# A change to a kernel

A Trainium2 kernel in raw Bass. Each change is traced through the code before it is run; then its result is given, and at the end why.

## The inputs

From the reference program:

~~~python
kernel_name = 'mk_xattn_ffn_d1_seqx_r4_aa7a8a'
~~~

The reference program's inputs, by name, type and shape:

~~~text
x: float32 [4, 512, 512]
ctx_2048: float32 [4, 512, 512]
L0_xattn_ln_w: float32 [512]
L0_xattn_ln_b: float32 [512]
L0_xattn_wq: float32 [2048, 512]
L0_xattn_wq_scale: float32 []
L0_xattn_q_in_scale: float32 [512]
L0_xattn_wqx: float32 [2048, 512]
L0_xattn_wqx_scale: float32 []
L0_xattn_qx_in_scale: float32 [512]
L0_xattn_wk: float32 [1024, 512]
L0_xattn_wk_scale: float32 []
L0_xattn_k_in_scale: float32 [512]
L0_xattn_wv: float32 [1024, 512]
L0_xattn_wv_scale: float32 []
L0_xattn_v_in_scale: float32 [512]
L0_xattn_w_kv_x: float32 [2048, 512]
L0_xattn_qln_w: float32 [128]
L0_xattn_qln_b: float32 [128]
L0_xattn_kln_w: float32 [128]
L0_xattn_kln_b: float32 [128]
L0_xattn_qxln_w: float32 [128]
L0_xattn_qxln_b: float32 [128]
L0_xattn_kxln_w: float32 [128]
L0_xattn_kxln_b: float32 [128]
L0_xattn_wproj: float32 [512, 4096]
L0_xattn_proj_w_scale: float32 []
L0_xattn_proj_in_scale: float32 []
L0_xattn_proj_smooth: float32 [4096]
L0_ffn_wq_gate: int32 [1408, 512]
L0_ffn_s_gate: float32 [1408]
L0_ffn_wq_up: int32 [1408, 512]
L0_ffn_s_up: float32 [1408]
L0_ffn_wq_down: int32 [512, 1408]
L0_ffn_s_down: float32 [512]
~~~

## The kernel

This version passes the check below. Parts that the changes do not touch are left out, as marked.

~~~python
import itertools
from contextlib import ExitStack
import numpy as np
import concourse.bass as bass
from concourse import mybir
F32 = mybir.dt.float32
BF16 = mybir.dt.bfloat16
I16 = mybir.dt.int16
I32 = mybir.dt.int32
ALU = mybir.AluOpType
ACT = mybir.ActivationFunctionType
AX_X = mybir.AxisListType.X
P = 128
B, T, DM = 4, 512, 512
NTOK = B * T
G, D = 8, 128
HPG = 2
NH = G * HPG
CH = DM // P
TT = T // P
# ... lines 21 to 23 left out
GW = 8 * D
WP_HALF = 2 * NH // 2
HEADS = 2 * HPG
UNITS = HEADS * TT
# ... lines 28 to 31 left out
EXPONENT = 0x7F80
MIN_BINADE = 2.0 ** -6
KEEP4 = 24.0
MAX_BINADE = 256.0
PP_BUFS = 4
PT_BUFS = 4
FREE = 1
# ... lines 39 to 47 left out
def block_kernel(nc, x, ctx_t, w_group, w_proj, w_ffn, cols, s_down, out):
# ... lines 49 to 54 left out
    smooth_dram = nc.dram_tensor("inverse_smooth", (G, HEADS * D), F32, kind="Internal").ap()
    stack = ExitStack()
    with stack:
        def sb(name, shape, dt):
            return stack.enter_context(nc.sbuf_tensor(name, shape, dt))
        def psum(name):
            return stack.enter_context(nc.psum_tensor(name, [P, 512], F32))
        def sem(name):
            return stack.enter_context(nc.semaphore(name))
        wide = sb("wide", [P, 65536], BF16)
        local = sb("local", [P, 38720], BF16)
        v_hi = sb("v_hi", [P, 2, 2, TT, D + 2], BF16)
        rsmooth = sb("rsmooth", [P, 2 * HEADS * D], F32)
        inv_smooth = sb("inv_smooth", [P, G * HEADS], F32)
        ln_scale = sb("ln_scale", [P, SETS * CH], F32)
# ... lines 70 to 75 stand in the diff
        pscale = sb("pscale", [P, 1], F32)
        centre = sb("centre", [P, 8], F32)
        minus_half = sb("minus_half", [P, TT], F32)
        stats = sb("stats", [P, TT, 6], F32)
        moments = sb("moments", [P, TT, 2], F32)
        spread = sb("spread", [P, TT], F32)
        neg_mean = sb("neg_mean", [P, TT], F32)
        rstd = sb("rstd", [P, TT], F32)
        shift = sb("shift", [P, TT], F32)
        w_sum = sb("w_sum", [P, 8], F32)
        w_mean = sb("w_mean", [P, 8], F32)
        w_shift = sb("w_shift", [P, 2 * 8], F32)
        wcentre = sb("wcentre", [P, CH * 8], F32)
        neg_max = sb("neg_max", [P, 4], F32)
        r_sum = sb("r_sum", [P, 4], F32)
        sq_sum = sb("sq_sum", [P, 2, 4], F32)
        head_rstd = sb("head_rstd", [P, 2, 4], F32)
        warm = sb("warm", [P, 1], F32)
        class Carve:
            def __init__(self, region):
                self.region, self.at = region, 0
            def __call__(self, shape, dt):
                n = int(np.prod(shape)) * (2 if dt in (F32, I32) else 1)
# ... lines 99 to 113 left out
        carve = Carve(wide)
# ... lines 115 to 126 left out
        carve = home(0)
# ... lines 128 to 131 left out
        carve = home(2 * RB)
# ... lines 133 to 144 left out
        carve = Carve(local)
        carve.at = 2 * 2 * 2 * 3 * T + 2 * 2 * TT * D
        z2 = carve([TT, DM], F32)
        mag = carve([SETS * 2 * T], BF16)
        ctx_raw = carve([CH, T], F32)
        rscale = mag[:, 0:2 * SETS * CH].bitcast(F32)
        carve = Carve(local)
        qk_hi = carve([2, 2, 3, T], BF16)
        qk_lo = carve([2, 2, 3, T], BF16)
        v_lo = carve([2, 2, TT, D], BF16)
# ... lines 155 to 161 stand in the diff
        heads_n = carve([2, T], BF16)
        heads_t = carve([HEADS, T], BF16)
        sq = carve([3, D + 2], F32)
        qk_full = carve([2, T], F32)
        carve = Carve(local)
        x1 = carve([2 * TT * DM], F32)
        z3 = carve([TT, DM], F32)
        y_out = carve([2, DM], F32)
        sdown = carve([DM], F32)
        h_hi = carve([HC, T], BF16)
        h_lo = carve([HC, T], BF16)
        zt_hi = carve([CH, T], BF16)
        zt_lo = carve([CH, T], BF16)
        ps_s = [psum(f"ps_s{i}") for i in range(2)]
        ps_pj = [psum(f"ps_pj{i}") for i in range(2)]
        ps_qt = psum("ps_qt")
# ... lines 178 to 183 stand in the diff
        OUT_BANKS = [*EARLY_BANKS, ps_s[1]]
        START_BANKS = [*ps_pj, *ps_s]
        def raw(c):
            return w_raw[:, bass.ds((c % 2) * GW, GW)]
        waited_act = sem("waited_act")
        waited_dve = sem("waited_dve")
        waited_sp = sem("waited_sp")
        smooth_in = sem("smooth_in")
        smooth_inverted = sem("smooth_inverted")
        smooth_out = sem("smooth_out")
        cols_in = sem("cols_in")
        ident_zero = sem("ident_zero")
        ones_set = sem("ones_set")
        const_ready = sem("const_ready")
# ... lines 198 to 222 left out
        vhi_done = sem("vhi_done")
        vlo_done = sem("vlo_done")
        red_done = sem("red_done")
        rstd_done = sem("rstd_done")
        qn_done = sem("qn_done")
        qt_done = sem("qt_done")
        full_done = sem("full_done")
        qklo_done = sem("qklo_done")
        s_done = sem("s_done")
        max_done = sem("max_done")
# ... lines 233 to 240 stand in the diff
        mag_done = sem("mag_done")
        total_done = sem("total_done")
        clipped = sem("clipped")
        heads_done = sem("heads_done")
        heads_stored = sem("heads_stored")
        cast_out = [sem(f"cast_out{i}") for i in range(WP_CASTS + FFN_CASTS)]
        offset_done = sem("offset_done")
        tail_in = [sem(f"tail_in{i}") for i in range(2)]
        heads_piece = [sem(f"heads_piece{i}") for i in range(2)]
        early_in = [sem(f"early_in{i}") for i in range(G)]
# ... lines 251 to 285 left out
        SLOTS = B * UNITS
        GROUP_TILES = B * TILES
        GROUP_HEADS = B * HEADS
        MAX_LAG, EXP_LAG, LO_LAG, TURN_LAG = 1, 1, 1, 3
        PV_LAG, Y_LAG, HEAD_LAG, STORE_LAG = 5, 6, 10, 12
# ... lines 291 to 293 left out
        QUANT_LAG, QUANT_END_LAG = 6, 9
        SCALE_CUTS = (0, 1, 4, 5, 7)
        FIRST_PREP = {"sums": (6, 16, 26, 37), "scale0": (8, 18, 28, 38), "scale1": (9, 19, 29, 39),
                      "scale2": (10, 20, 31, 41), "scale3": (11, 21, 32, 42), "hi0": (12, 22, 33, 43),
                      "hi1": (13, 23, 34, 44), "lo": (14, 24, 36, 46)}
        PREP = {"sums": 3, "scale0": 6, "scale1": 7, "scale2": 10, "scale3": 11, "hi0": 14, "hi1": 14, "lo": 15}
        PREP_BASE = (-20, -4, 12, 28)
        EARLY_LOADS, HALF_STEP = 2, 2
        LOAD_BASE = (-32, -16, 0, 16)
# ... lines 303 to 308 stand in the diff
        OUT_FIRST = HEADS_FIRST + 2
        NEXT_HEADS, NEXT_CLIP = SLOTS + 3, SLOTS + 7
        SUM_SLOTS = (SLOTS + 6, SLOTS + 6, SLOTS + 8)
        NEXT_CUTS = (0, 22, 26, G * HEADS)
        EARLY_TILES, OUT_PAIR, DRAIN_STEP, THIRD_LAG = 3, HEADS // 2, 16, 4
        X_FIRST, X_DONE = WP_PIECES, WP_PIECES + TT
        GU_DONE = X_DONE + CH * 2 * HID // GW
        LAST_AT = SLOTS * (G - 1)
        TAIL_AT = [LAST_AT - SLOTS + 52 + 2 * n for n in range(WP_PIECES // 2)]
        TAIL_AT += [LAST_AT + 4 + 19 * n // 10 for n in range(GU_DONE - WP_PIECES // 2)]
        TAIL_AT += [LAST_AT + SLOTS + 6 + n for n in range(WD_PIECES)]
# ... lines 320 to 330 left out
        def slots(last):
            return range(SLOTS + (TAIL if last else 0))
        def unit_at(slot, lag, first):
            u = slot - lag
            return [u] if u < SLOTS and (u >= 0 or not first) else []
        def head_at(slot, lag, first):
            u = slot - lag - (TT - 1)
            return [u // TT] if u % TT == 0 and u < SLOTS and (u >= 0 or not first) else []
# ... lines 339 to 346 left out
        def prep_at(g, slot, step):
            at = SLOTS * g + slot
            found = [CH + c for c in range(CH) if at == FIRST_PREP[step][c]]
            return found + [CH * t + c for t in range(2, G) for c in range(CH)
                            if at == SLOTS * (t - 1) + PREP_BASE[c] + PREP[step]]
        def load_at(n):
            return FIRST_LOADS.get(n, SLOTS * (n // CH - 1) + LOAD_BASE[n % CH])
# ... lines 354 to 364 left out
        def smooth_rows_of(group_index, head):
            return rsmooth[:, bass.ds((group_index % 2) * (HEADS * D) + head * D, D)]
# ... lines 367 to 392 left out
        def _(sp):
            for first in (w_loaded, heads_stored, *out_stored):
                sp.sem_inc(first, 16 * FREE)
# ... lines 396 to 400 left out
            def load_weights(c):
                if c >= 2:
                    sp.wait_ge(w_loaded, 16 * (c - 1 + FREE))
# ... lines 404 to 424 left out
            sp.dma_start(rsmooth[:, 0:HEADS * D], smooth_dram[0].partition_broadcast(P)).then_inc(smooth_in, 16)
# ... lines 426 to 447 left out
            def load_heads(p):
                if p == 0:
                    sp.wait_ge(proj_done, GROUP_TILES * G)
                    sp.wait_ge(heads_stored, 16 * (GROUP_HEADS * (G - 1) + HEADS + FREE))
                if p >= 2:
                    sp.wait_ge(heads_piece[p % 2], 16 * (p // 2))
                h = p % 2 * OUT_PAIR
                sp.dma_start(heads_in[:, p // 2, h:h + OUT_PAIR].rearrange("p h t -> p (h t)"),
                             heads_dram[0, p // 2][:, h * T:(h + OUT_PAIR) * T]).then_inc(heads_piece[p % 2], 16)
            def load_next_heads(half):
                if half == 0:
                    sp.wait_ge(heads_stored, 16 * (GROUP_HEADS * (G - 1) + 2 * HEADS + FREE))
                for i in range(G // 2):
                    q = half * (G // 2) + i
                    sp.dma_start(early_heads[:, q], heads_dram[1, q].rearrange("p (h t) -> p h t", h=HEADS)[:, :, 0:P])\
# ... lines 463 to 476 stand in the diff
                    if SLOTS * g + slot in TAIL_AT:
                        tail_load(TAIL_AT.index(SLOTS * g + slot))
                    if last and HEADS_FIRST <= slot < HEADS_FIRST + HEADS_PIECES:
                        load_heads(slot - HEADS_FIRST)
                    if last and NEXT_HEADS <= slot < NEXT_HEADS + 2:
                        load_next_heads(slot - NEXT_HEADS)
                    if slot == SMOOTH_SLOT and not last:
# ... lines 484 to 499 stand in the diff
                        sp.dma_start(dst, heads_t[:, h]).then_inc(heads_stored, 16)
            for g in range(G):
                group(g, g == 0, g == G - 1)
            sp.wait_ge(heads_done, B * HEADS * G)
            sp.dma_start(sdown[:], s_down).then_inc(sdown_in, 16)
            def store(b, tt):
                sp.wait_ge(out_ready, TT * b + tt + 1)
                dst = out_tiles[b, tt] if isinstance(b, int) else out_tiles[bass.ds(b, 1), tt].rearrange("o p d -> (o p) d")
                sp.dma_start(dst, y_out[:, tt % 2]).then_inc(out_stored[tt % 2], 16)
            sp.wait_ge(heads_stored, 16 * (GROUP_HEADS * G + FREE))
# ... lines 510 to 512 left out
                             heads_dram[bass.ds(b, 1)].rearrange("o g p n -> p (o g) n")).then_inc(heads_back, 16)
                sp.wait_ge(x1_done, TT * b)
                sp.dma_start(x_res[:], x_tiles[bass.ds(b, 1)].rearrange("o p t d -> (o p) t d")).then_inc(x_back, 16)
                for tt in range(TT):
                    store(b - 1, tt)
            for tt in range(TT):
                store(B - 1, tt)
            for stored in out_stored:
                sp.wait_ge(stored, 16 * (B * TT // 2 + FREE))
        @block.tensor
# ... lines 523 to 528 stand in the diff
                    pe.wait_ge(ln_z, b + 1)
                if n >= len(IN_BANKS):
                    pe.wait_ge(in_scaled, n + 1 - len(IN_BANKS))
                for tt in range(TT):
                    last = tr(IN_BANKS[n % len(IN_BANKS)][:, tt * P:(tt + 1) * P], z2[:, tt, c * P:(c + 1) * P], ident[:])
                last.then_inc(zt_done, 1)
            for b in range(B - 1):
                for c in range(CH):
                    turn_in(b, c)
            def w_at(par, part, c, at, n):
                start = part * PART + c * GW + at
                return w_par(par, start, n)
            def project(b, i, half, par, t):
# ... lines 542 to 549 left out
                cross = i >= TT
                jobs = []
                if not cross:
# ... lines 553 to 559 left out
                for at, n, terms in (jobs[:1] if half == 0 else jobs[1:]):
                    for k, (lhs, c, part) in enumerate(terms):
                        last = mm(dst[:, at:at + n], lhs, w_at(par, part, c, cross * 512 + at, n),
# ... lines 563 to 565 left out
            def out_matmul(bank, tt, f):
                last = mm(bank[:], heads_in[:, f // HEADS, f % HEADS, tt * P:(tt + 1) * P], wp_rows(f, 1)[:, 0],
# ... lines 568 to 570 left out
            def turn_qk(q, j, n, tiles):
# ... lines 572 to 575 left out
                for i in range(TT):
                    last = tr(ps_qt[:, i * P:(i + 1) * P], qn[:, q % 2 * TT + i, h * D:(h + 1) * D], ident[:])
# ... lines 578 to 581 left out
                if i == TT:
                    pe.wait_ge(ctx_lo_done, 1)
                for half in range(2):
                    project(0, i, half, 0, i)
                for c in {TT + 1: (0,), TT + 2: (1, 2)}.get(i, ()):
                    turn_in(B - 1, c)
            turn_qk(0, 0, 0, TT)
            turn_in(B - 1, CH - 1)
            turn_qk(0, 1, 1, TT)
            turn_qk(0, 2, 2, TT)
# ... lines 592 to 609 stand in the diff
                        turns = GROUP_TURNS * g + 3 * (2 * b + cross)
                        if qt == 0:
                            pe.wait_ge(qklo_done, turns + 1)
                            pe.wait_ge(full_done, turns + 2 + hh)
                        if not first or u >= 2:
                            pe.wait_ge(exp_done, SLOTS * g + u - 1)
                        qs = slice(qt * P, (qt + 1) * P)
                        q_h, q_l = qk_hi[:, b % 2, cross, hh, qs], qk_lo[:, b % 2, cross, hh, qs]
                        k_h, k_l = qk_hi[:, b % 2, cross, 2], qk_lo[:, b % 2, cross, 2]
                        mm(ps_s[u % 2][:], q_h, k_h, start=True, stop=False)
                        mm(ps_s[u % 2][:], q_h, k_l, start=False, stop=False)
# ... lines 621 to 626 stand in the diff
                        if tt == 0 and f == 0:
                            for landed, count in tail_waits(WP_PIECES):
                                pe.wait_ge(landed, count)
                            pe.wait_ge(qn_done, GROUP_TILES * G)
                        if tt == 2 and f == 0:
                            pe.wait_ge(full_done, GROUP_TURNS * G)
                        if tt == 0 and f % OUT_PAIR == 0:
                            pe.wait_ge(clipped, f // OUT_PAIR + 1)
                        if tt == EARLY_TILES and f == 0:
                            pe.wait_ge(exp_done, SLOTS * G)
                        out_matmul(OUT_BANKS[tt], tt, f)
                    k, half = slot // 2, slot % 2
                    if k < (GROUP_TILES - TILES if last else GROUP_TILES):
                        b, i = k // TILES, k % TILES
                        if k == GROUP_TILES - TILES and half == 0:
                            pe.wait_ge(w_ready, CH * g + 2 * CH + W_FREE)
                        if first and b + 1 < B and i == 0 and half == 0:
                            pe.wait_ge(xq_done, pieces_until(b + 1))
# ... lines 645 to 652 stand in the diff
                for f in range(*NEXT_CUTS[part:part + 2]):
                    last = mm(ps_s[0][:], early_heads[:, f // HEADS, f % HEADS], wp_rows(f, 1)[:, 0],
                              start=(f == 0), stop=(f == G * HEADS - 1))
                if part == len(NEXT_CUTS) - 2:
                    last.then_inc(pj_done, 1)
            def out_projection(b, done=0):
                pe.wait_ge(clipped, HEADS_PIECES + b)
                for tt in range(done, TT):
                    if tt >= 2:
                        pe.wait_ge(x1_done, TT * b + tt - 1)
                    for f in range(G * HEADS):
                        out_matmul(ps_s[tt % 2], tt, f)
            def turn_z(b, tt):
# ... lines 666 to 671 left out
                for c in range(CH):
                    last = tr(ps_zt[tt % 2][:, c * P:(c + 1) * P], z3[:, tt, c * P:(c + 1) * P], ident[:])
                last.then_inc(z3t_done, 1)
            def gate_up(b):
                pe.wait_ge(ztlo_done, TT * (b + 1))
                for m in range(HC):
                    for k, bank, signal in ((0, ps_pj[m % 2], gate_done), (1, ps_up[m % 2], up_done)):
                        if m >= 2:
                            pe.wait_ge(hid_done, HC * b + m - 1)
                        for c in range(CH):
                            w = wgu[:, c, k * HID + m * P:k * HID + (m + 1) * P]
                            mm(bank[:], w, zt_hi[:, c], start=(c == 0), stop=False)
                            last = mm(bank[:], w, zt_lo[:, c], start=False, stop=(c == CH - 1))
                        last.then_inc(signal, 1)
            def down(b, tt, overlapped):
# ... lines 687 to 690 left out
                for m in range(HC):
# ... lines 692 to 694 left out
                    mm(ps_s[tt % 2][:], h_hi[:, m, ts], wd[:, m], start=(m == 0), stop=False)
                    last = mm(ps_s[tt % 2][:], h_lo[:, m, ts], wd[:, m], start=False, stop=(m == HC - 1))
# ... lines 697 to 724 left out
        def _(act):
            a = nc.scalar.activation
            def weight_scale(c):
                act.wait_ge(w_step, 2 * (c + 1))
                for h in range(7):
                    head = raw(c)[:, h * D:(h + 1) * D]
# ... lines 731 to 733 left out
            def weight_hi(par, c, count, half=None):
                act.wait_ge(w_scaled, count)
                act.sem_inc(waited_act, 1)
                at, end = (half * GW // 2, (half + 1) * GW // 2) if half is not None else (0, GW)
                done = a(w_par(par, c * GW + at, end - at), raw(c)[:, at:end], ACT.Copy)
                if half != 0:
                    done.then_inc(w_hi_done, 1)
            act.wait_ge(const_ready, 2)
# ... lines 742 to 757 left out
            def ctx_part(b):
                act.wait_ge(ctx_loaded, 16 * (b + 1))
                a(ctx_hi[b][:], ctx_in(b), ACT.Copy).then_inc(ctx_hi_done, 1)
# ... lines 761 to 778 left out
            def squares(i, t):
                act.wait_ge(proj_done, t + 1)
                act.wait_ge(red_done, t)
                a(sq[:, :, 0:D], tile_bank(i, t)[:, 0:3 * D].rearrange("p (h d) -> p h d", h=3), ACT.Square).then_inc(sq_done, 1)
            def v_part(b, i, t):
                a(v_hi[:, b % 2, i // TT, i % TT, 0:D], tile_bank(i, t)[:, 3 * D:4 * D], ACT.Copy).then_inc(vhi_done, 1)
            def head_norm(i, t, turns):
# ... lines 786 to 789 left out
                for h in range(3):
                    hs = slice(h * D, (h + 1) * D)
                    last = a(qn[:, i, hs], tile_bank(i, t)[:, hs], ACT.Copy, scale=head_rstd[:, i % 2, h:h + 1])
                last.then_inc(qn_done, 1)
            def qk_columns(q, j):
                cross = q % 2
                if j == 0:
                    return qscaled[:, 4 + cross:5 + cross], c_("kxln_b") if cross else c_("kln_b")
                return qscaled[:, 2 * cross:2 * cross + 1], qscaled[:, 2 * cross + 1:2 * cross + 2]
            def qk_high(q, j, n):
                act.wait_ge(qt_done, n + 1)
                b, cross = quad_place(q)
                w, bias = qk_columns(q, j)
                a(qk_hi[:, b, cross, HEAD_OF_TURN[j]], ps_qt[:], ACT.Identity, bias=bias, scale=w)
# ... lines 804 to 846 left out
            def group(g, first, last):
                for slot in slots(last):
# ... lines 849 to 852 left out
                        v_part(b, i, t)
                    for q, j in turn_at(slot, FULL_LAG, first, last):
                        qk_whole(q, j, GROUP_TURNS * g + 3 * (2 + q) + j)
                    for half in range(2 if first else 0):
                        for n in prep_at(g, slot, f"hi{half}"):
                            if n >= 2 * CH:
                                continue
                            if n == CH and half == 0:
                                act.wait_ge(ctx_lo_done, ctx_pieces(2))
# ... lines 862 to 874 stand in the diff
                        head_norm(tile_place(k)[1], GROUP_TILES * g + TILES + k, GROUP_TURNS * g + 3 * (1 + k // TT))
                    for q, j in turn_at(slot, QK_LAG, first, last):
                        qk_high(q, j, GROUP_TURNS * g + 3 * (2 + q) + j)
            for g in range(G):
                group(g, g == 0, g == G - 1)
            def finish(b):
                for tt in range(TT):
                    act.wait_ge(z3t_done, TT * b + tt + 1)
                    a(zt_hi[:, :, tt * P:(tt + 1) * P], ps_zt[tt % 2].rearrange("p (c t) -> p c t", c=CH), ACT.Copy)\
                        .then_inc(zthi_done, 1)
                def h_part(m):
                    act.wait_ge(hid_done, HC * b + m + 1)
                    a(h_hi[:, m], hid[:, m % 2], ACT.Copy).then_inc(hhi_done, 1)
# ... lines 888 to 891 left out
                    a(silu[:, m % 2], ps_pj[m % 2][:], ACT.Silu, scale=c_("s_gate", m)).then_inc(silu_done, 1)
                    if m >= 1:
                        h_part(m - 1)
                h_part(HC - 1)
            with act.Fori(0, B) as b:
                finish(b)
        @block.gpsimd
        def _(pool):
            nc.gpsimd.memset(ident[:], 0.0).then_inc(ident_zero, 1)
# ... lines 901 to 906 stand in the diff
                pool.wait_ge(ln_var, n + 1)
                return tt_(rstd[:], spread[:], minus_half[:, 0:TT], ALU.pow)
            def cast(n):
                if n < WP_CASTS:
                    cols_of = slice(WP_CUT * n, WP_CUT * (n + 1))
                    src, dst = w_proj[:, cols_of], packed[:, cols_of]
                else:
                    at = FFN_CUT * (n - WP_CASTS)
                    end = min(at + FFN_CUT, CH * 2 * HID + HC * DM)
                    src, dst = w_ffn[:, at:end], packed[:, GU_AT + at:GU_AT + end]
                nc.gpsimd.dma_start(dst, src).then_inc(cast_out[n], 16)
            pool.wait_ge(const_ready, 2)
            power(0).then_inc(ln_rstd, 1)
            for b in range(1, B):
# ... lines 921 to 924 left out
                tt_(shift[:], neg_mean[:], rstd[:], ALU.mult).then_inc(ln_rstd, 1)
# ... lines 926 to 931 left out
            def qk_rest(q, j, n):
                pool.wait_ge(full_done, n + 1)
                b, cross = quad_place(q)
                h = HEAD_OF_TURN[j]
                tt_(qk_lo[:, b, cross, h], qk_full[:, (q + j) % 2], qk_hi[:, b, cross, h], ALU.subtract)\
# ... lines 937 to 943 left out
            def group(g, first, last):
                for slot in slots(last):
                    for q, j in turn_at(slot, REST_LAG, first, last):
                        qk_rest(q, j, GROUP_TURNS * g + 3 * (2 + q) + j)
                    for u in unit_at(slot, LO_LAG, first):
                        pool.wait_ge(exp_done, SLOTS * g + u + 1)
                        tt_(pp[:, u % PP_BUFS, 1], p_exp[:, u % 2], pp[:, u % PP_BUFS, 0], ALU.subtract)\
                            .then_inc(plo_done, 1)
# ... lines 952 to 961 left out
        def _(dve):
            v = nc.vector
            dve.sem_inc(w_ready, W_FREE)
            dve.sem_inc(y_done, UNIT_FREE)
            v.memset(v_hi[:, :, :, :, D:D + 2].rearrange("p a b c n -> p (a b c) n"), 1.0)
            v.memset(centre[:], 1.0 / D).then_inc(ones_set, 1)
# ... lines 968 to 971 left out
            v.tensor_tensor(pscale[:], c_("proj_in"), c_("proj_w"), ALU.mult)
            for k, (name, factor) in enumerate((("qln_w", 1.0), ("qln_b", D ** -0.5), ("qxln_w", 1.0), ("qxln_b", D ** -0.5),
                                                ("kln_w", D ** 0.5), ("kxln_w", D ** 0.5))):
                v.tensor_scalar(qscaled[:, k:k + 1], c_(name), factor, None, ALU.mult)
# ... lines 976 to 978 left out
            v.memset(sq[:, :, D:D + 2], D * EPS)
            v.memset(wscale[:], 1.0).then_inc(ones_set, 1)
            dve.wait_ge(ones_set, 3)
            for s in range(SETS):
                sets = slice(s * CH, (s + 1) * CH)
                v.tensor_tensor(ln_scale[:, sets], c_("ln_w", 0, CH), rscale[:, sets], ALU.mult)
                v.tensor_tensor(ln_bias[:, sets], c_("ln_b", 0, CH), rscale[:, sets], ALU.mult)
            for k, s in ((0, 0), (1, 0), (2, 2), (3, 3), (4, 1), (5, 1)):
                last = v.tensor_scalar(wscale[:].rearrange("p (c k) -> p c k", k=8)[:, :, k], c_("in_scale", s * CH, CH),
                                       c_("w_scale", s), None, ALU.mult)
            last.then_inc(scales_ready, 1)
            dve.wait_ge(scales_ready, 1)
            for c in range(ACT_FIRST, CH):
                v.scalar_tensor_tensor(wcentre[:, 8 * c:8 * c + 8], wscale[:, 8 * c:8 * c + 8], -1.0, centre[:],
                                       ALU.mult, ALU.mult).then_inc(wcentre_set, 1)
            def weight_sums(c, count):
                if count <= 2:
                    if c == 1:
                        dve.wait_ge(w_second, 16)
                    else:
                        dve.wait_ge(w_loaded, 16 * (1 + FREE))
# ... lines 1000 to 1002 left out
                v.tensor_reduce(w_sum[:].rearrange("p (s k) -> p s k", s=2)[:, :, 0:3],
                                raw(c).rearrange("p (s k d) -> p s k d", s=2, k=4)[:, :, 0:3], AX_X, ALU.add).then_inc(w_step, 1)
                dve.wait_ge(w_step, 2 * count - 1)
                v.tensor_tensor(w_mean[:], w_sum[:], centre[:], ALU.mult).then_inc(w_step, 1)
            def weight_scale(c, piece, count):
                if piece == 0:
                    dve.wait_ge(w_step, 2 * count)
                for k in range(SCALE_CUTS[piece], SCALE_CUTS[piece + 1]):
                    head = raw(c)[:, k * D:(k + 1) * D]
                    last = v.tensor_scalar(head, head, w_mean[:, k:k + 1], wscale[:, 8 * c + k:8 * c + k + 1],
                                           ALU.subtract, ALU.mult)
# ... lines 1014 to 1026 left out
            def ln_moments(n):
                dve.wait_ge(ln_step, LN_STEPS * n + TT)
                dve.sem_inc(waited_dve, 1)
# ... lines 1030 to 1032 left out
            def ln_variance(n):
                v.tensor_scalar(spread[:], moments[:, :, 1], EPS, None, ALU.add).then_inc(ln_var, 1)
            def ln_twice_variance(n):
                if n >= 1:
                    dve.wait_ge(ln_rstd, n)
                v.tensor_scalar(neg_mean[:], moments[:, :, 0], -1.0, None, ALU.mult)
                v.tensor_scalar(spread[:], moments[:, :, 1], 1.0 + EPS, EPS * EPS, ALU.mult, ALU.add).then_inc(ln_var, 1)
            def ln_apply(n, src, dst):
                dve.wait_ge(ln_rstd, n + 1)
                for tt in range(TT):
                    last = v.tensor_scalar(dst[:, tt], src(tt), moments[:, tt, 0:1], rstd[:, tt:tt + 1],
                                           ALU.subtract, ALU.mult)
# ... lines 1045 to 1050 left out
            def quantise(n, b, c, wide_by, between={}):
# ... lines 1052 to 1056 left out
                v.tensor_scalar(magnitude.bitcast(I16), val.bitcast(I16), EXPONENT, None, ALU.bitwise_and)\
# ... lines 1058 to 1061 left out
                v.tensor_scalar(magnitude, magnitude, MIN_BINADE, KEEP4, ALU.max, ALU.mult).then_inc(quant_step, 1)
# ... lines 1063 to 1065 left out
                v.tensor_tensor(val, val, magnitude, ALU.add).then_inc(quant_step, 1)
# ... lines 1067 to 1070 left out
            def quantise_late(c, step):
# ... lines 1072 to 1078 left out
                if step == 1:
                    dve.wait_ge(xq_done, n)
                    dve.wait_ge(ctx_lo_done, ctx_pieces(CTX_DIRECT))
                    dve.sem_inc(waited_dve, 1)
                    v.tensor_scalar(magnitude.bitcast(I16), val.bitcast(I16), EXPONENT, None, ALU.bitwise_and)\
                        .then_inc(quant_step, 1)
                if step == 2:
                    v.tensor_scalar(magnitude, magnitude, MIN_BINADE, KEEP4, ALU.max, ALU.mult).then_inc(quant_step, 1)
                if step == 3:
                    v.tensor_tensor(val, val, magnitude, ALU.add).then_inc(quant_step, 1)
# ... lines 1089 to 1108 left out
            def head_squares(i, t):
                dve.wait_ge(sq_done, t + 1)
                v.tensor_reduce(sq_sum[:, i % 2, 0:3], sq[:, :, 0:D + 1], AX_X, ALU.add)\
                    .then_inc(red_done, 1)
            def v_rest(b, i, t):
                dve.wait_ge(vhi_done, t + 1)
                v.tensor_tensor(v_lo[:, b % 2, i // TT, i % TT], tile_bank(i, t)[:, 3 * D:4 * D],
                                v_hi[:, b % 2, i // TT, i % TT, 0:D], ALU.subtract).then_inc(vlo_done, 1)
# ... lines 1117 to 1119 left out
            def weight_shifts(c):
                dve.wait_ge(w_loaded, 16 * (c + FREE))
                dve.wait_ge(w_step, 2 * c)
                v.tensor_reduce(w_sum[:].rearrange("p (s k) -> p s k", s=2)[:, :, 0:3],
                                raw(c).rearrange("p (s k d) -> p s k d", s=2, k=4)[:, :, 0:3], AX_X, ALU.add).then_inc(w_step, 1)
                dve.wait_ge(w_step, 2 * c + 1)
                dve.wait_ge(wcentre_set, CH - ACT_FIRST)
                v.tensor_tensor(w_shift[:, 8 * (c % 2):8 * (c % 2) + 8], w_sum[:], wcentre[:, 8 * c:8 * c + 8], ALU.mult)\
# ... lines 1128 to 1166 left out
            def take_offset(n):
# ... lines 1168 to 1170 left out
                v.tensor_scalar(view, view, -ZERO_POINT, None, ALU.add).then_inc(offset_done, 1)
# ... lines 1172 to 1179 left out
            def first_sum(tt):
# ... lines 1181 to 1184 left out
                v.scalar_tensor_tensor(x1_at(0, tt), OUT_BANKS[tt][:], pscale[:, 0:1], x_res[:, tt], ALU.mult, ALU.add)\
# ... lines 1186 to 1188 left out
            def first_norm():
# ... lines 1190 to 1192 left out
                for tt in range(TT):
                    v.tensor_scalar(z3[:, tt], x1_at(0, tt), moments[:, tt, 0:1], rstd[:, tt:tt + 1],
                                    ALU.subtract, ALU.mult).then_inc(first_z, 1)
            def group(g, first, last):
                for slot in slots(last):
                    for u in unit_at(slot, Y_LAG, first):
                        dve.wait_ge(pv_done, SLOTS * g + u + 1)
                        v.reciprocal(r_sum[:, u % 4:u % 4 + 1], ps_o[u % 2][:, D:D + 1]).then_inc(rsum_done, 1)
                    for u in unit_at(slot, MAX_LAG, first):
                        dve.wait_ge(s_done, SLOTS * g + u + 1)
                        v.tensor_reduce(neg_max[:, u % 4:u % 4 + 1], ps_s[u % 2][:], AX_X, ALU.max, negate=True)\
                            .then_inc(max_done, 1)
                    for u in unit_at(slot, Y_LAG, first):
                        H, qt = u // TT, u % TT
                        dve.wait_ge(rsum_done, SLOTS * g + u + 1)
                        if u % SLOTS == 0:
                            dve.wait_ge(smooth_in, 16 * (g + u // SLOTS + 1))
                        dve.sem_inc(waited_dve, 1)
                        v.scalar_tensor_tensor(y[:, H % 2, qt * D:(qt + 1) * D], ps_o[u % 2][:, 0:D],
# ... lines 1212 to 1217 stand in the diff
                    for n, at in enumerate(LATE_SLOTS if first else ()):
                        if slot == at:
                            quantise_late(LATE_FROM + n // (QUANT_STEPS + 1), n % (QUANT_STEPS + 1))
                    for n in prep_at(g, slot, "sums"):
                        weight_sums(n % CH, n + 1)
                    if last and CLIP_FIRST <= slot < CLIP_FIRST + HEADS_PIECES:
                        clip_piece(slot - CLIP_FIRST)
                    for tt in range(EARLY_TILES):
                        if last and slot == SUM_SLOTS[tt]:
                            first_sum(tt)
                    if last and slot == NEXT_CLIP:
                        for landed in early_in:
                            dve.wait_ge(landed, 16)
                        view = early_heads.rearrange("p g h t -> p (g h t)")
                        v.tensor_scalar(view, view, FP8_MAX, -FP8_MAX, ALU.min, ALU.max).then_inc(early_clipped, 1)
# ... lines 1233 to 1240 stand in the diff
                            weight_scale(n % CH, piece, n + 1)
                    for n in prep_at(g, slot, "hi0"):
                        if n >= 2 * CH:
                            weight_hi(n // CH % 2, n % CH, n + 1)
                    for n in prep_at(g, slot, "lo"):
                        weight_lo(n // CH % 2, n % CH, n + 1)
                    for n in range(X_DONE, GU_DONE):
                        if SLOTS * g + slot == TAIL_AT[n] + OFFSET_LAG:
# ... lines 1249 to 1260 stand in the diff
            for g in range(G):
                group(g, g == 0, g == G - 1)
            def residual(b, banks):
                dve.wait_ge(x_back, 16 * b)
                for tt in range(TT):
                    dve.wait_ge(pj_done, TT * b + tt + 1)
                    v.scalar_tensor_tensor(x1_at(b, tt), banks[tt][:], pscale[:, 0:1], x_res[:, tt], ALU.mult, ALU.add)\
                        .then_inc(x1_done, 1)
                dve.wait_ge(x1_done, TT * (b + 1))
                dve.sem_inc(waited_dve, 1)
                layer_norm(B + b, lambda tt: x1_at(b, tt), z3)
            def output(b, tt):
                dve.wait_ge(down_done, TT * b + tt + 1)
                v.tensor_tensor(scaled[:, tt % 2], ps_s[tt % 2][:], sdown[:], ALU.mult).then_inc(scaled_done, 1)
                dve.wait_ge(scaled_done, TT * b + tt + 1)
                dve.wait_ge(out_stored[tt % 2], 16 * (TT // 2 * b + tt // 2 + FREE))
                v.tensor_tensor(y_out[:, tt % 2], scaled[:, tt % 2], x1_at(b, tt), ALU.add).then_inc(out_ready, 1)
# ... lines 1278 to 1282 left out
            def hidden(b, clip_next):
                for m in range(HC):
# ... lines 1285 to 1288 left out
                    v.scalar_tensor_tensor(hid[:, m % 2], ps_up[m % 2][:], c_("s_up", m), silu[:, m % 2],
                                           ALU.mult, ALU.mult).then_inc(hid_done, 1)
# ... lines 1291 to 1318 left out
def kernel(**inputs):
# ... lines 1320 to 1327 left out
    w_group = np.concatenate([per_group(xa["wq"], 256), per_group(xa["wk"], 128), per_group(xa["wv"], 128),
                              per_group(xa["wqx"], 256), per_group(kvx[:G * D], 128), per_group(kvx[G * D:], 128)], axis=2)
    order = [f for g in range(G) for f in (2 * g, 2 * g + 1, NH + 2 * g, NH + 2 * g + 1)]
    w_proj = xa["wproj"].T.reshape(2 * NH, D, DM)[order].reshape(2 * NH * D, DM)
    smooth = xa["proj_smooth"].reshape(2 * NH, D)[order].reshape(P, G * HEADS)
# ... lines 1333 to 1363 left out
~~~

## The check

Each version is built for the chip and then run in the instruction-level simulator with its race detector on. The run must end, and the outputs must be finite and agree with the reference within bounds. A version can fail by a data race, a semaphore race, a deadlock, NaN or inf, wrong values, a read of memory that it has not written, or a refusal by the build. The simulator fills memory that was never written with NaN and refuses most reads of bytes that still belong to an earlier tile. The race detector takes semaphore waits and drains, with what follows from them, as order. Queue order serves between TensorE's matmuls and transposes, except in the row-tile case below; on another engine it does not order a compute instruction's write after an earlier compute instruction's read, whatever the distance. It also counts as data races, when nothing orders them, two engines on one PSUM bank and 32-partition quadrant, reads included; two matmuls from different row tiles of one tiling mode into one bank and quadrant; and two Pool instructions in which different Q7 cores both read or both write the same 16 partitions, the cores being counted from each operand's start partition. A wait on an engine's compute instruction covers its earlier compute instructions. Most reads of SBUF or PSUM bytes last written under another tensor's name are refused, padding included.

## Change 1, to the kernel above

~~~diff
--- before.py
+++ after.py
@@ -70,6 +70,7 @@
         ln_bias = sb("ln_bias", [P, SETS * CH], F32)
         w_raw = sb("w_raw", [P, 2 * GW], F32)
         ident = sb("ident", [P, P], F32)
+        ident16 = sb("ident16", [P, P], BF16)
         col = sb("col", [P, NCOLS], F32)
         wscale = sb("wscale", [P, CH * 8], F32)
         qscaled = sb("qscaled", [P, 6], F32)
@@ -155,7 +156,7 @@
         pp = carve([PP_BUFS, 2, T], BF16)
         p_exp = carve([2, T], F32)
         y = carve([2, T], BF16)
-        carve.at += T
+        magnitudes = carve([T], BF16)
         summed = carve([T], BF16)
         pt = carve([PT_BUFS, 2 * TT, P], BF16)
         qn = carve([TILES, 3 * D], F32)
@@ -178,6 +179,7 @@
         ps_y = psum("ps_y")
         ps_o = [psum(f"ps_o{i}") for i in range(2)]
         ps_zt = [ps_qt, ps_y]
+        ps_turn = ps_y[:].bitcast(BF16)
         IN_BANKS = [*ps_o, ps_y]
         ps_up = ps_o
         EARLY_BANKS = [*ps_pj, ps_qt]
@@ -233,8 +235,10 @@
         exp_done = sem("exp_done")
         rsum_done = sem("rsum_done")
         plo_done = sem("plo_done")
-        pt_landed = [sem(f"pt_landed{i}") for i in range(PT_BUFS)]
-        turned = [sem(f"turned{i}") for i in range(2)]
+        p_turned = sem("p_turned")
+        p_copied = [sem(f"p_copied{i}") for i in range(2)]
+        heads_turned = sem("heads_turned")
+        heads_copied = sem("heads_copied")
         pv_done = sem("pv_done")
         y_done = sem("y_done")
         binade_done = sem("binade_done")
@@ -303,6 +307,8 @@
         FIRST_LOADS = {CH + 2: 19, CH + 3: 30, 2 * CH: 42, 2 * CH + 1: 52}
         SMOOTH_SLOT = 36
         UNIT_FREE = PV_LAG
+        COPY_LAG, HEAD_COPY_LAG = TURN_LAG + 1, HEAD_LAG + 1
+        HEAD_TURN = HEAD_LAG + TT - 1 - TURN_LAG
         TAIL = 4 + STORE_LAG
         HEADS_FIRST, HEADS_PIECES = SLOTS - UNITS + 3, 2 * G
         CLIP_FIRST = HEADS_FIRST + 1
@@ -463,14 +469,6 @@
                         .then_inc(early_in[q], 16)
             def group(g, first, last):
                 for slot in slots(last):
-                    for u in unit_at(slot, TURN_LAG, first):
-                        sp.wait_ge(plo_done, SLOTS * g + u + 1)
-                        sp.sem_inc(waited_sp, 1)
-                        if not first or u >= PT_BUFS:
-                            sp.wait_ge(pv_done, SLOTS * g + u - PT_BUFS + 1)
-                            sp.sem_inc(waited_sp, 1)
-                        sp.dma_start_transpose(pt[:, u % PT_BUFS], pp[:, u % PP_BUFS].rearrange("p h t -> p (h t)"))\
-                            .then_inc(pt_landed[u % PT_BUFS], 16)
                     for n, half in itertools.product(range(CH + EARLY_LOADS, CH * G), range(2)):
                         if SLOTS * g + slot == load_at(n) + HALF_STEP * half:
                             load_half(n, half)
@@ -484,16 +482,8 @@
                         sp.wait_ge(y_done, SLOTS * g + UNIT_FREE)
                         rows = smooth_dram[bass.ds(g + 1, 1)].rearrange("o n -> (o n)").partition_broadcast(P)
                         sp.dma_start(rsmooth[:, bass.ds(((g + 1) % 2) * (HEADS * D), HEADS * D)], rows).then_inc(smooth_in, 16)
-                    for H in head_at(slot, HEAD_LAG, first):
-                        sp.wait_ge(heads_done, GROUP_HEADS * g + H + 1)
-                        sp.sem_inc(waited_sp, 1)
-                        if not first or H >= HEADS:
-                            sp.wait_ge(heads_stored, 16 * (GROUP_HEADS * g + H - HEADS + 1 + FREE))
-                            sp.sem_inc(waited_sp, 1)
-                        sp.dma_start_transpose(heads_t[:, H % HEADS].rearrange("p (q s) -> p q s", s=P), heads_n[:, H % 2])\
-                            .then_inc(turned[H % 2], 16)
                     for H in head_at(slot, STORE_LAG, first):
-                        sp.wait_ge(turned[H % 2], 16 * GROUP_HEADS // 2 * g + 16 * (H // 2 + 1))
+                        sp.wait_ge(heads_copied, GROUP_HEADS * g + H + 1)
                         sp.wait_ge(heads_stored, 16 * (GROUP_HEADS * g + H + FREE))
                         h = H % HEADS
                         dst = heads_dram[H // HEADS % B, g + H // GROUP_HEADS][:, h * T:(h + 1) * T]
@@ -523,6 +513,7 @@
         def _(pe):
             mm, tr = nc.tensor.matmul, nc.tensor.transpose
             pe.wait_ge(const_ready, 1)
+            pe.wait_ge(ident_zero, 2)
             def turn_in(b, c):
                 n = CH * b + c
                 if c == 0:
@@ -592,18 +583,6 @@
             pe.wait_ge(qn_done, TILES)
             def group(g, first, last):
                 for slot in slots(last):
-                    for u in unit_at(slot, PV_LAG, first):
-                        b, cross = u // UNITS, u // TT % HEADS // HPG
-                        pe.wait_ge(pt_landed[u % PT_BUFS], 16 * SLOTS // PT_BUFS * g + 16 * (u // PT_BUFS + 1))
-                        pe.wait_ge(y_done, SLOTS * g + u - 1 + UNIT_FREE)
-                        acc = ps_o[u % 2][:, 0:D + 1]
-                        for tc in range(TT):
-                            vh, vl = v_hi[:, b % 2, cross, tc, 0:D + 1], v_lo[:, b % 2, cross, tc]
-                            ph, pl = pt[:, u % PT_BUFS, tc], pt[:, u % PT_BUFS, TT + tc]
-                            mm(acc, ph, vh, start=(tc == 0), stop=False)
-                            mm(acc[:, 0:D], ph, vl, start=False, stop=False)
-                            last_mm = mm(acc, pl, vh, start=False, stop=(tc == TT - 1))
-                        last_mm.then_inc(pv_done, 1)
                     for u in unit_at(slot, 0, first):
                         b, head, qt = u // UNITS, u // TT % HEADS, u % TT
                         cross, hh = head // HPG, head % HPG
@@ -621,6 +600,18 @@
                         if qt == 0:
                             pe.wait_ge(qklo_done, turns + 2 + hh)
                         mm(ps_s[u % 2][:], q_l, k_h, start=False, stop=True).then_inc(s_done, 1)
+                    for u in unit_at(slot, PV_LAG, first):
+                        b, cross = u // UNITS, u // TT % HEADS // HPG
+                        pe.wait_ge(p_copied[u % 2], SLOTS // 2 * g + u // 2 + 1)
+                        pe.wait_ge(y_done, SLOTS * g + u - 1 + UNIT_FREE)
+                        acc = ps_o[u % 2][:, 0:D + 1]
+                        for tc in range(TT):
+                            vh, vl = v_hi[:, b % 2, cross, tc, 0:D + 1], v_lo[:, b % 2, cross, tc]
+                            ph, pl = pt[:, u % PT_BUFS, tc], pt[:, u % PT_BUFS, TT + tc]
+                            mm(acc, ph, vh, start=(tc == 0), stop=False)
+                            mm(acc[:, 0:D], ph, vl, start=False, stop=False)
+                            last_mm = mm(acc, pl, vh, start=False, stop=(tc == TT - 1))
+                        last_mm.then_inc(pv_done, 1)
                     for q, j in turn_at(slot, 0, first, last):
                         turn_qk(q, j, GROUP_TURNS * g + 3 * (2 + q) + j, GROUP_TILES * g + TT * (3 + q))
                     for tt, f in out_list(slot) if last else ():
@@ -645,8 +636,26 @@
                         if first and b + 1 < B and i == TT and half == 1:
                             pe.wait_ge(ctx_lo_done, ctx_pieces(b + 1))
                         project((b + 1) % B, i, half, (g + 1) % 2 if b == B - 1 else g % 2, GROUP_TILES * g + TILES + k)
+                    for u in unit_at(slot, TURN_LAG, first):
+                        pe.wait_ge(plo_done, SLOTS * g + u + 1)
+                        if not first or u >= 1:
+                            pe.wait_ge(p_copied[(u - 1) % 2], SLOTS // 2 * g + (u - 1) // 2 + 1)
+                        if not first or u >= HEAD_TURN + 1:
+                            pe.wait_ge(heads_copied, GROUP_HEADS * g + (u - HEAD_TURN - 1) // TT + 1)
+                        for j in range(2 * TT):
+                            turned = tr(ps_turn[:, j * P:(j + 1) * P], pp[:, u % PP_BUFS, j // TT, j % TT * P:(j % TT + 1) * P],
+                                        ident16[:])
+                        turned.then_inc(p_turned, 1)
+                    for H in head_at(slot, HEAD_LAG, first):
+                        u = min(TT * H + HEAD_TURN, SLOTS - 1)
+                        pe.wait_ge(heads_done, GROUP_HEADS * g + H + 1)
+                        pe.wait_ge(p_copied[u % 2], SLOTS // 2 * g + u // 2 + 1)
+                        for j in range(TT):
+                            turned = tr(ps_turn[:, j * P:(j + 1) * P], heads_n[:, H % 2, j * P:(j + 1) * P], ident16[:])
+                        turned.then_inc(heads_turned, 1)
             for g in range(G):
                 group(g, g == 0, g == G - 1)
+            pe.wait_ge(heads_copied, GROUP_HEADS * G)
             def next_projection(part):
                 if part == 0:
                     pe.wait_ge(early_clipped, 1)
@@ -862,13 +871,24 @@
                             if n == CH + 2 and half == 0:
                                 act.wait_ge(xq_done, pieces_until(B - 1))
                             weight_hi(n // CH % 2, n % CH, n + 1, half)
+                    for u in unit_at(slot, COPY_LAG, first):
+                        if u % 2 == 0:
+                            act.wait_ge(p_turned, SLOTS * g + u + 1)
+                            if not first or u >= PT_BUFS:
+                                act.wait_ge(pv_done, SLOTS * g + u - PT_BUFS + 1)
+                            a(pt[:, u % PT_BUFS].rearrange("p c q -> p (c q)"), ps_turn, ACT.Copy).then_inc(p_copied[0], 1)
+                    for H in head_at(slot, HEAD_COPY_LAG, first):
+                        act.wait_ge(heads_turned, GROUP_HEADS * g + H + 1)
+                        if not first or H >= HEADS:
+                            act.wait_ge(heads_stored, 16 * (GROUP_HEADS * g + H - HEADS + 1 + FREE))
+                        a(heads_t[:, H % HEADS], ps_turn[:, 0:T], ACT.Copy).then_inc(heads_copied, 1)
                     for u in unit_at(slot, EXP_LAG, first):
                         act.wait_ge(max_done, SLOTS * g + u + 1)
                         if not first or u >= 2:
                             act.wait_ge(plo_done, SLOTS * g + u - 1)
                         a(p_exp[:, u % 2], ps_s[u % 2][:], ACT.Exp, bias=neg_max[:, u % 4:u % 4 + 1])
                         if not first or u >= PP_BUFS:
-                            act.wait_ge(pt_landed[u % PT_BUFS], 16 * SLOTS // PT_BUFS * g + 16 * (u // PT_BUFS))
+                            act.wait_ge(p_turned, SLOTS * g + u - PP_BUFS + 1)
                         a(pp[:, u % PP_BUFS, 0], ps_s[u % 2][:], ACT.Exp, bias=neg_max[:, u % 4:u % 4 + 1])\
                             .then_inc(exp_done, 1)
                     for k in tile_at(slot, QN_LAG, first, last):
@@ -901,6 +921,8 @@
             pool.wait_ge(ident_zero, 1)
             nc.gpsimd.affine_select(out=ident[:], in_=ident[:], compare_op=ALU.not_equal, fill=1.0, base=0,
                                     pattern=[[-1, P]], channel_multiplier=1).then_inc(const_ready, 1)
+            pool.wait_ge(const_ready, 1)
+            nc.gpsimd.tensor_copy(ident16[:], ident[:]).then_inc(ident_zero, 1)
             nc.gpsimd.memset(minus_half[:], -0.5).then_inc(const_ready, 1)
             tt_ = nc.gpsimd.tensor_tensor
             def power(n):
@@ -1212,6 +1234,12 @@
                                                r_sum[:, u % 4:u % 4 + 1],
                                                smooth_rows_of(g + H // GROUP_HEADS, H % HEADS), ALU.mult, ALU.mult)\
                             .then_inc(y_done, 1)
+                    for u in unit_at(slot, COPY_LAG, first):
+                        if u % 2 == 1:
+                            dve.wait_ge(p_turned, SLOTS * g + u + 1)
+                            if not first or u >= PT_BUFS:
+                                dve.wait_ge(pv_done, SLOTS * g + u - PT_BUFS + 1)
+                            v.tensor_copy(pt[:, u % PT_BUFS].rearrange("p c q -> p (c q)"), ps_turn).then_inc(p_copied[1], 1)
                     for n, at in enumerate(CTX_SLOTS if first else ()):
                         if slot == at:
                             ctx_piece(CTX_DIRECT + n // CH, n % CH)
@@ -1233,8 +1261,8 @@
                     for H in head_at(slot, QUANT_END_LAG, first):
                         dve.wait_ge(total_done, GROUP_HEADS * g + H + 1)
                         if not first or H >= 2:
-                            dve.wait_ge(turned[H % 2], 16 * GROUP_HEADS // 2 * g + 16 * (H // 2))
-                        v.scalar_tensor_tensor(heads_n[:, H % 2], ps_y[:], -KEEP4, summed, ALU.mult, ALU.add)\
+                            dve.wait_ge(heads_turned, GROUP_HEADS * g + H - 1)
+                        v.scalar_tensor_tensor(heads_n[:, H % 2], magnitudes, -KEEP4, summed, ALU.mult, ALU.add)\
                             .then_inc(heads_done, 1)
                     for piece in range(len(SCALE_CUTS) - 1):
                         for n in prep_at(g, slot, f"scale{piece}"):
@@ -1249,12 +1277,12 @@
                             take_offset(n)
                     for H in head_at(slot, QUANT_LAG, first):
                         dve.wait_ge(y_done, SLOTS * g + TT * (H + 1) + UNIT_FREE)
-                        v.tensor_scalar(ps_y[:, T // 2:T].bitcast(I32), y[:, H % 2].bitcast(I32), EXPONENT << 16 | EXPONENT, None,
+                        v.tensor_scalar(magnitudes.bitcast(I32), y[:, H % 2].bitcast(I32), EXPONENT << 16 | EXPONENT, None,
                                         ALU.bitwise_and).then_inc(binade_done, 1)
                         dve.wait_ge(binade_done, GROUP_HEADS * g + H + 1)
-                        v.tensor_scalar(ps_y[:], ps_y[:, T // 2:T].bitcast(BF16), MIN_BINADE, MAX_BINADE, ALU.max, ALU.min).then_inc(mag_done, 1)
+                        v.tensor_scalar(magnitudes, magnitudes, MIN_BINADE, MAX_BINADE, ALU.max, ALU.min).then_inc(mag_done, 1)
                         dve.wait_ge(mag_done, GROUP_HEADS * g + H + 1)
-                        v.scalar_tensor_tensor(summed, ps_y[:], KEEP4, y[:, H % 2], ALU.mult, ALU.add).then_inc(total_done, 1)
+                        v.scalar_tensor_tensor(summed, magnitudes, KEEP4, y[:, H % 2], ALU.mult, ALU.add).then_inc(total_done, 1)
                     for k in tile_at(slot, VAR_LAG, first, last):
                         head_squares(tile_place(k)[1], GROUP_TILES * g + TILES + k)
                         v_rest(*tile_place(k), GROUP_TILES * g + TILES + k)
~~~

### Trace

Step 1. The hunks in order.
- `ident16` [P,P] BF16 is added, 256 bytes per partition.
- The `carve.at += T` gap becomes `magnitudes`, the same T elements.
- `ps_turn = ps_y[:].bitcast(BF16)`: 1024 bf16, the whole ps_y bank.
- `pt_landed` and `turned` go; `p_turned`, `p_copied[2]`, `heads_turned`, `heads_copied` come.
- Constants: COPY_LAG 4, HEAD_COPY_LAG 11, HEAD_TURN = 10+4-1-3 = 10.
- SP loses both DMA transposes; the store now waits on `heads_copied`.
- PE gains `ident_zero >= 2`, moves PV after S, adds P turns and head turns into ps_turn, and waits for all `heads_copied` after the groups.
- ACT copies even units and heads out of ps_turn; DVE copies odd units. The exp guard becomes `p_turned`.
- Pool makes ident16.
- DVE quantisation moves from ps_y to `magnitudes`.

Step 2. Space. The growth is 256 bytes. Known tensors: wide 131072, local 77440, v_hi 4160, rsmooth 4096, w_raw 8192, ident 512, and about a kilobyte of small ones, near 226.5 KB with NCOLS left out, against 229376 active. The total cannot be closed exactly because NCOLS and the builder's limit are not printed; 256 bytes fit under the active size. Local carve: 14336+4096+2048+1024+512+512+4096+6144+1024+2048+780+2048 = 38668 (taking TILES as 8), within 38720.

Step 3. Operands. Are bf16 transposes into PSUM legal? The Trainium skill's PSUM page says that transposes write the input dtype and that 2-byte elements go in pairs, right where each run is even and word aligned. Each turn writes 128 elements at byte 256·j, so it is right. ACT and DVE only read bf16 from PSUM. Layout: turn j gives pt[k, j, q] from pp[q, j//TT, j%TT·128+k], which is what the removed DMA transpose gave. Heads: four blocks into 0:512, the same as `(q s)`.

Step 4. ident16. Pool waits `const_ready >= 1` after affine_select, copies, and increments `ident_zero` to 2. PE waits for 2 before any turn. Only printed Pool increments reach these thresholds.

Step 5. Magnitudes on DVE. The binades from 2^-6 to 256 are exact in bf16. Order: binade_done, mag_done, total_done are waited in turn. Does binade of H+1 overwrite bytes that END of H still reads? END H is at slot 4H+12, the next QUANT at 4H+13, which waits y_done for unit 4H+7, issued in slot 4H+13 after END H. That wait covers END H. Whether the late quantise uses this gap is in left-out lines.

Step 6. P turns in a steady state. PE slot s turns u=s-3 and waits p_copied of u-1. For u=0: plo_done 1 only. For u=1: p_copied[0] >= 1. For u=12: p_copied[1] >= 6, which is the copy of unit 11. Copies run in slot u+4 and wait p_turned u+1 and pv_done u-3 (PV of unit u-4, slot u+1). pp is reused by exp u after p_turned >= u-3, which is the turn of u-4. pt is guarded likewise. No cycle shows: the copy of u-1 stands in slot s of ACT or DVE and needs PE's slot s-1 turn.

Step 7. First use of ps_y. turn_in n=14 used it (14%3=2), and its reader is in left-out lines. The first P turn has the same plo_done chain that formerly stood before PV 0 wrote ps_o[0], the bank of turn_in 15, one turn later. Nothing printed shows a hole.

Step 8. Head turns in a steady state. Head H turns in slot 4H+13, after P turn u=4H+10, and waits its copy: H=0 waits p_copied[0] >= 6 at g=0, right. The next P turn, u=4H+11, waits heads_copied (u-11)//4+1 = H+1. So the ACT read of head H in slot 4H+14 is closed before ps_turn is rewritten. Across a group edge, H=-3 at slot 1 gives u=-2, count 32g-1+1 = 32g, correct for unit 62 of the previous group.

Step 9. The tail of the last group, slots 64 to 79. The last P turn is u=63 in slot 66; it waits heads_copied for (63-11)//4+1 = 14, head 13. Head 14 turns in slot 69, with u = min(66,63) = 63, and waits p_copied[1] for unit 63. Good. Head 15 turns in slot 73, with u = min(70,63) = 63 again: it waits `heads_done` 16 in the group and the same p_copied count, already met. The previous user of ps_turn is now head 14, not unit 63. Its reader is ACT's `a(heads_t[:, H % HEADS], ps_turn[:, 0:T], ACT.Copy)` of slot 70. No P turn lies between, so no `heads_copied` wait lies between.

Step 10. Can another chain order that copy before head 15's transposes? heads_done for head 15 comes from DVE at slot 72, which waits total_done and `heads_turned >= 16g + 14`, the turn of head 13. Its y_done, pv_done and p_copied needs end with unit 63. PE's printed waits for the group's output matmuls are: tail loads, qn_done, full_done, clipped, exp_done 64G. The exp of unit 63 is in ACT slot 64, before the copy of head 14. DVE's NEXT_CLIP at slot 71 waits early_in, loaded by SP at 67 and 68 behind the storing of 8 heads only. SP waits for head 14's copy at store slot 71, and a load issued later than that would have to be waited on by DVE before slot 72; the left-out tail lines offer no visible such path. The full `heads_copied` wait comes only after the groups.

Step 11. So PE may write ps_turn 0:512 for head 15 while ACT still reads head 14 there. These are two engines on one bank and all four quadrants, unordered; transposes also replace the data. A long ACT delay makes it real as well.

Step 12. Weighing. Space, dtype, layout and steady-state counts close. The tail pair, heads 14 and 15, stays open on every schedule as an unordered read and write. The forecast is a data race on the ps_y bank in the last group's tail.

Verdict before the run: it fails with a data race (chance of passing: 13 in 100).

### Result

The version failed with a data race.

~~~text
PsumBankConflict: PSUM bank conflict (core 0): PE WRITE(ps_y) and the earlier Activation READ(ps_y) both use PSUM bank 5, partitions 0-31, and nothing orders them: the earlier instruction is Activation instruction #3178 and engine PE is only synchronized with Activation instructions through #3177.
Prior Instruction I-32503 : ACT Activation wait:S[heads_stored]>=1984 out=[dt.bfloat16@local_set+34816:[[38720, 128], [1, 512]]] in=[dt.bfloat16@ps_y_set:[[1024, 128], [1, 512]], 0, 1, 0] func=ActivationFunctionType.Copy  update:S[heads_copied]++1
Current Instruction I-24023 :  PE Matmult wait:S[p_copied1]>=256 out=[dt.bfloat16@ps_y_set:[[1024, 128], [1, 128]]] in=[dt.bfloat16@ident16_set:[[128, 128], [1, 128]], dt.bfloat16@local_set+33280:[[38720, 128], [1, 128]]] start_tensor_calc=True stop_tensor_calc=True is_transpose=True tile_size=(128, 128) tile_position=(0, 0) 
~~~

## Trying a fix

Steps 9 to 11 found this fault. The ACT wait `heads_stored`>=1984 is 16*(112+14-4+1+1), the copy of head 14; the PE wait `p_copied1`>=256 is 32*7+31+1, met at unit 63, before head 15's turns. Nothing there awaits `heads_copied`, so each head turn must await the previous head's copy.

~~~diff
--- before.py
+++ after.py
@@ -650,4 +650,6 @@
                         u = min(TT * H + HEAD_TURN, SLOTS - 1)
                         pe.wait_ge(heads_done, GROUP_HEADS * g + H + 1)
+                        if not first or H >= 1:
+                            pe.wait_ge(heads_copied, GROUP_HEADS * g + H)
                         pe.wait_ge(p_copied[u % 2], SLOTS // 2 * g + u // 2 + 1)
                         for j in range(TT):
~~~

For head 15 of the last group the new count is 112+15 = 127, reached exactly by head 14's copy, so ACT's read precedes the transposes. Elsewhere the intervening P turn has already awaited that count. The copy of head H-1 needs only the turn of H-1 and the store of H-5+1 = H-4 or older, so no cycle appears. Head H's own copy increments after this wait. The remaining risk is a fault hidden in the output tail, where ps_y and `local` are reused. Chance of passing: 86 in 100.

The patched version passed the check.

The run confirms the forecast: the patch cures the race, and the check found no second fault. Only head 15 of the last group needs the line. The forecast's "H-5+1 = H-4" is false: the copy of head H-1 waits for the store of head H-5, and also follows earlier ACT work. The patched version was not run on a chip.

## Why change 1 failed

Before the change the heads went through DMA transposes from SBUF to SBUF, so no PSUM bank was shared between PE and ACT for them. The rule that decides the case is in the check's text and in the Trainium skill's PSUM page: two engines on one bank and quadrant need an order. A chip would be harmed if ACT ran late: a collision raises an error and spoils reads, or head 15's data replaces head 14's before the copy. How often that timing occurs was not measured.

The trace in hindsight. The forecast was right. Step 9 decided it, and step 11 names the pair of accesses. Step 10 has a false phrase, "behind the storing of 8 heads only". Before its load in slot 67, SP has passed head 12's store in slot 63, which waits for `heads_copied` 125 and for heads 0 to 11 stored; by the load in slot 68 it has also waited for head 13's copy. Head 14 is still not covered, so the finding holds. Step 7 (the reader of `turn_in` 14), step 2's total, step 5's late quantise and step 10's tail path leaned on left-out lines. The message settles step 10's path, and the build and the passing run of the patched version settle the space and steps 5 and 7.

To carry over. When two kinds of work share a PSUM bank and one kind's waits protect the other's reader, check the drain tail, where the protecting kind has ended and a clamped index such as `min(..., SLOTS - 1)` repeats an already met count.
